# State-space scan, causal attention and routed experts with final norm

A Trainium2 kernel in Tile, and a series of changes to it. Each change is traced through the code, then its result is given.

The kernel takes four sequences of 256 tokens through a selective scan, causal attention with 16 heads, and a routed mixture of 16 experts with a shared expert, and ends with a layer norm. Python loops unroll the work. A ramp of 34 scan units finishes the scan of sequence 0, then 67 slots overlap heads, scans and jobs that `weave` advances one generator step at a time. Expert blocks 0 to 7 and most of the shared expert's work for sequences 2 and 3 are interleaved by a string of letters, blocks 40 to 46 run inside `tc.If`, and blocks 8 to 39 are computed behind it. The eight PSUM banks are lent out through one-slot pools, later also through the three slots of `gu_ps`, and through the rotating list `banks`. Data dependencies and slot releases order the engines, and `manual_schedule` keeps the written order of the code inside it on the compute engines.

## The inputs

The reference program's inputs, by name, type and shape:

~~~text
L0_attn_x: float32 [4, 256, 256]
L0_attn_W_in: float32 [1024, 256]
L0_attn_conv_w: float32 [512, 4]
L0_attn_conv_b: float32 [512]
L0_attn_W_x: float32 [160, 512]
L0_attn_W_dt: float32 [512, 128]
L0_attn_b_dt: float32 [512]
L0_attn_A_log: float32 [512, 16]
L0_attn_Dp: float32 [512]
L0_attn_W_out: float32 [256, 512]
L0_ffn_positions: int32 [2, 128]
L0_ffn_ln1_w: float32 [256]
L0_ffn_ln2_w: float32 [256]
L0_ffn_q_w: float32 [3072, 256]
L0_ffn_kv_w: float32 [4160, 256]
L0_ffn_o_w: float32 [256, 2048]
L0_ffn_gate_w: float32 [16, 256]
L0_ffn_w1: float32 [16, 352, 256]
L0_ffn_w2: float32 [16, 256, 176]
L0_ffn_sh_gu_w: float32 [704, 256]
L0_ffn_sh_down_w: float32 [256, 352]
~~~

## The kernel

This version passes the check below. Parts that the changes do not touch are left out, as marked.

~~~python
from contextlib import ExitStack
from itertools import chain
import concourse.bass as bass
import concourse.tile as tile
from concourse import mybir
from concourse.bass import ds, ts
from concourse.masks import make_causal_mask, make_identity
from concourse._compat import with_exitstack
F32 = mybir.dt.float32
I32 = mybir.dt.int32
AF = mybir.ActivationFunctionType
ALU = mybir.AluOpType
AX = mybir.AxisListType
PSUM = bass.MemoryType.PSUM
DRAM = bass.MemoryType.DRAM
P = 128
B, S, D = 4, 256, 256
T = B * S
NT = T // P
HT = T // 512
KD = D // P
DI = 512
NC = DI // P
NS = 16
DC = 4
BY_PE = (1,)
NH = 16
HG = 4
HD = 128
QHD = 192
NE, FI, TOPK = 16, 176, 4
SHI = 352
NRC = NE * FI // P
NSC = (SHI + P - 1) // P
NCH = NRC + NSC
LN_EPS, RMS_EPS = 1e-5, 1e-6
CAP = T
NB = (T * TOPK) // P + NE - 1
NB_ALL = (T * TOPK) // P + NE // 2
NB_EARLY = 8
assert NB_EARLY * P <= (B - 1) * S * TOPK - NE * (P - 1) + P - 1
PLANNED = [range(0, NB_EARLY), range(NB_EARLY, 2 * NB_EARLY), range(2 * NB_EARLY, NB_ALL), range(NB_ALL, NB)]
ROW = D + 2 * NE
FAR = 8191
NEG = -1e30
# ... lines 46 to 64 left out
):
    nc = tc.nc
    TB = S // P
    NP = NC // 2
    scale = QHD**-0.5
    const = ctx.enter_context(tc.tile_pool(name="const", bufs=1))
    state = ctx.enter_context(tc.tile_pool(name="state", bufs=1))
    small = ctx.enter_context(tc.tile_pool(name="small", bufs=3))
    dram = ctx.enter_context(tc.tile_pool(name="dram", bufs=1, space=DRAM))
    x1 = [state.tile([P, TB, D], F32, name=f"x1_{b}") for b in range(B)]
    rows = dram.tile([NE * CAP + P, ROW], F32, name="rows")
    results = [dram.tile([T, D], F32, name=f"results{i}") for i in range(2)]
    bc_dram = [dram.tile([2, NS, S], F32, name=f"bc_dram{b}") for b in range(B)]
    chan_sb = const.tile([P, NC, DC + 3 + NS], F32, name="chan_sb")
# ... lines 79 to 82 left out
    a_neg = const.tile([P, NC, NS], F32, name="a_neg")
    norms_sb = const.tile([P, 2, KD], F32, name="norms_sb")
    gate_sb = const.tile([P, KD, NE], F32, name="gate_sb")
    ident = const.tile([P, P], F32, name="ident")
    mask = const.tile([P, 3 * P], F32, name="mask")
    upper = const.tile([P, P], F32, name="upper")
    ones = const.tile([P, P], F32, name="ones")
    zeros = const.tile([P, ROW], F32, name="zeros")
    ranks = const.tile([P, TB, TOPK], F32, name="ranks")
    starts = const.tile([P, NE], F32, name="starts")
    dest = const.tile([P, NT], F32, name="dest")
    total = const.tile([P, NE], F32, name="total")
    minus_half = const.tile([P, NT], F32, name="minus_half")
    eps = const.tile([P, 1], F32, name="eps")
    sh_up = const.tile([P, NSC, 2, KD, P], F32, name="sh_up")
    sh_down = const.tile([P, NSC, D], F32, name="sh_down")
    w_o_sb = const.tile([P, NH, D], F32, name="w_o_sb")
    qk_in = ctx.enter_context(tc.tile_pool(name="qk_in", bufs=3))
    v_in = ctx.enter_context(tc.tile_pool(name="v_in", bufs=2))
    a_x = ctx.enter_context(tc.tile_pool(name="a_x", bufs=2))
    a_x2 = ctx.enter_context(tc.tile_pool(name="a_x2", bufs=2))
    a_qk = ctx.enter_context(tc.tile_pool(name="a_qk", bufs=3))
    a_v = ctx.enter_context(tc.tile_pool(name="a_v", bufs=2))
    a_p = ctx.enter_context(tc.tile_pool(name="a_p", bufs=3))
    a_xn = ctx.enter_context(tc.tile_pool(name="a_xn", bufs=2))
    r_tmp = ctx.enter_context(tc.tile_pool(name="r_tmp", bufs=1))
    a_at = ctx.enter_context(tc.tile_pool(name="a_at", bufs=10))
    r_xs = ctx.enter_context(tc.tile_pool(name="r_xs", bufs=2))
    e_w = ctx.enter_context(tc.tile_pool(name="e_w", bufs=NSC + 1))
    e_tmp = ctx.enter_context(tc.tile_pool(name="e_tmp", bufs=2))
    pq_ps = ctx.enter_context(tc.tile_pool(name="pq_ps", bufs=1, space=PSUM))
    px_ps = ctx.enter_context(tc.tile_pool(name="px_ps", bufs=1, space=PSUM))
    sc_ps = ctx.enter_context(tc.tile_pool(name="sc_ps", bufs=1, space=PSUM))
    pt_ps = ctx.enter_context(tc.tile_pool(name="pt_ps", bufs=1, space=PSUM))
    acc_ps = ctx.enter_context(tc.tile_pool(name="acc_ps", bufs=1, space=PSUM))
    gu_ps = None
    psum = ExitStack()
    da_ps = psum.enter_context(tc.tile_pool(name="da_ps", bufs=1, space=PSUM))
    h_ps = psum.enter_context(tc.tile_pool(name="h_ps", bufs=1, space=PSUM))
    mamba = ExitStack()
    m_w = mamba.enter_context(tc.tile_pool(name="m_w", bufs=1))
    m_x = mamba.enter_context(tc.tile_pool(name="m_x", bufs=2))
    m_keep = mamba.enter_context(tc.tile_pool(name="m_keep", bufs=1))
    m_two = mamba.enter_context(tc.tile_pool(name="m_two", bufs=2))
    m_tmp = mamba.enter_context(tc.tile_pool(name="m_tmp", bufs=4))
    m_bc = mamba.enter_context(tc.tile_pool(name="m_bc", bufs=2))
    m_s = mamba.enter_context(tc.tile_pool(name="m_s", bufs=3))
    m_hc = mamba.enter_context(tc.tile_pool(name="m_hc", bufs=2))
    w_in_sb = m_w.tile([P, 2 * NC, KD, P], F32, name="w_in_sb")
    w_x_sb = m_w.tile([P, NC, P + 2 * NS], F32, name="w_x_sb")
    w_dt_sb = m_w.tile([P, NC, P], F32, name="w_dt_sb")
    w_out_sb = m_w.tile([P, NC, D], F32, name="w_out_sb")
    taps = m_w.tile([P, NC, DC, P], F32, name="taps")
    xts = {}
    def load_x(b):
        xt = m_x.tile([P, KD, S], F32, tag="xt", name=f"xt{b}")
        nc.sync.dma_start(xt, x_t[:, :, ds(b * S, S)])
        xts[b] = xt
# ... lines 141 to 154 left out
    das = [da_ps.tile([P, 2, S], F32, name=f"da{i}") for i in range(2)]
# ... lines 156 to 180 left out
    def bank(shape, name):
        banks.append(banks.pop(0))
        return banks[-1][0].tile(shape, F32, tag=banks[-1][1], name=name)
    def transposed(srcs, which, dst, name):
        yield PE, 2 * P
        pt = bank([P, KD, S], f"tr{name}")
        for i, xn in enumerate(srcs):
            for k in range(KD):
                nc.tensor.transpose(pt[:, k, ts(i, P)], xn[:, ts(k, P)], ident)
        yield DVE, 2 * (S + OP)
        for k in range(KD):
            nc.vector.tensor_scalar_mul(dst[:, k, :], pt[:, k, :], norms_sb[:, which, k : k + 1])
    xnTs, p_os, x2s, x_nats, xns_of, xss, slots, soft = {}, {}, {}, {}, {}, {}, {}, {}
    OP, TINY = 60, 120
    PE, ACT, DVE, POOL, LATER = "PE", "ACT", "DVE", "POOL", "LATER"
    xcs, zss, deltas, us, ys, bcs = {}, {}, {}, {}, {}, {}
    def pair(pool, tag, b):
        return [pool.tile([P, 2, S], F32, tag=f"{tag}{p}", name=f"{tag}{b}_{p}") for p in range(NP)]
    def project(b, m, pt=None):
# ... lines 200 to 206 left out
        return pt
    def tap(acc, pt, p, j):
        for k in range(DC - 1):
            o = DC - 1 - k
            nc.vector.scalar_tensor_tensor(
                acc[:, j, o:], pt[:, j, 0 : S - o], conv_w(2 * p + j, k), acc[:, j, o:], ALU.mult, ALU.add
            )
    def last_tap(b, p, pt):
        acc = m_tmp.tile([P, 2, S], F32, tag="t", name=f"acc{b}_{p}")
# ... lines 216 to 219 left out
    def first_front():
# ... lines 221 to 225 left out
        dt, bc = sc_ps.tile([P, 2 * S], F32, tag="sc", name="dt"), pt_ps.tile([2 * NS, S], F32, tag="pt", name="bc")
        def warm(n):
            for _ in range(n):
                nc.tensor.matmul(dt[:, S:], zeros[:, 0:P], zeros[:, 0:S], start=True, stop=True)
        warm(8)
        pts = [project(0, 2 * p) for p in range(NP)]
        pzs = [project(0, NC), project(0, NC + 2, h_ps.tile([P, 2, S], F32, tag="h", name="z0_1"))]
# ... lines 233 to 247 left out
        dt_sb = m_keep.tile([P, S], F32, tag="dt_sb", name="dt_sb0")
        nc.scalar.copy(dt_sb, dt[:, 0:S])
        bc_sb = m_keep.tile([2 * NS, S], F32, tag="bc_sb", name="bc_sb0")
# ... lines 251 to 253 left out
        for p in range(NP):
            nc.vector.scalar_tensor_tensor(zs[p], zs[p], 1.0, pzs[p], ALU.add, ALU.mult)
        es, ws = ([m_tmp.tile([P, 2, S], F32, tag="t", name=f"{x}0_{p}") for p in range(NP)] for x in "ew")
        for p in range(NP):
            pts[p] = bank([P, 2, S], f"p_de0_{p}")
            for j in range(2):
                nc.tensor.matmul(pts[p][:, j, :], w_dt_sb[:, 2 * p + j, :], dt_sb, start=True, stop=True)
        for p in range(NP):
            for j in range(2):
                nc.scalar.activation(es[p][:, j, :], pts[p][:, j, :], AF.Abs, bias=b_dt(2 * p + j))
            nc.scalar.activation(es[p], es[p], AF.Exp, scale=-1.0)
            for j in range(2):
                nc.vector.tensor_scalar(
                    delta[p][:, j, :], pts[p][:, j, :], b_dt(2 * p + j), 0.0, ALU.add, ALU.max
                )
            nc.vector.tensor_scalar(ws[p], es[p], 1.0, -1.0, ALU.add, ALU.add)
            nc.vector.tensor_tensor(ws[p], es[p], ws[p], ALU.subtract)
            nc.vector.tensor_tensor(delta[p], delta[p], ws[p], ALU.add)
        for p in range(NP):
            nc.scalar.activation(es[p], es[p], AF.Ln, bias=1.0)
        for p in range(NP):
            nc.vector.tensor_tensor(delta[p], delta[p], es[p], ALU.add)
            nc.vector.tensor_tensor(u[p], delta[p], xc[p], ALU.mult)
            units[0][p].decay()
            units[0][p].feed()
        y_ps = [
            pool.tile([P, 2 * S], F32, tag=tag, name=f"y_ps{p}")
            for p, (pool, tag) in enumerate(((sc_ps, "sc"), (pt_ps, "pt")))
        ]
        for p in range(NP):
            for j in range(2):
                nc.scalar.mul(y[p][:, j, :], xc[p][:, j, :], d_skip(2 * p + j))
            nc.tensor.matmul(y_ps[p], ident, flat(y[p]), start=True, stop=False)
        next_x(0)
        return y_ps
    def turned_taps():
        for c in range(NC):
            for k in range(DC):
                nc.gpsimd.tensor_scalar(taps[:, c, k, :], ident, conv_w(c, k), None, ALU.mult)
    def conv_by_pe(b):
        xc = xcs[b] = pair(m_two, "xc", b)
        for p in range(NP):
# ... lines 296 to 298 left out
            xp = m_tmp.tile([P, 2, S], F32, tag="t", name=f"xp{b}_{p}")
# ... lines 300 to 310 left out
            acc = m_tmp.tile([P, 2, S], F32, tag="t", name=f"acc{b}_{p}")
# ... lines 312 to 316 left out
    def conv_steps(b):
        if b in BY_PE:
            return conv_by_pe(b)
        return conv_by_dve(b)
# ... lines 321 to 334 left out
    def delta_steps(b):
# ... lines 336 to 346 left out
        bc_sb = m_keep.tile([2 * NS, S], F32, tag="bc_sb", name=f"bc_sb{b}")
        nc.vector.tensor_copy(bc_sb, pt[0 : 2 * NS, 1, :])
        nc.sync.dma_start(bc_dram[b].rearrange("q n t -> (q n) t"), bc_sb)
        dt_sb = m_keep.tile([P, S], F32, tag="dt_sb", name=f"dt_sb{b}")
        nc.scalar.copy(dt_sb, pt[:, 0, :])
        delta = deltas[b] = pair(m_two, "de", b)
        es = [m_tmp.tile([P, 2, S], F32, tag="t", name=f"e{b}_{p}") for p in range(NP)]
# ... lines 354 to 365 left out
    def soft_steps(b):
        while b not in soft:
            yield LATER, 0
        xc, delta, es, ws = xcs[b], deltas[b], soft.pop(b), []
        u = us[b] = pair(m_two, "u", b)
        y = ys[b] = pair(m_two, "y", b)
        for p in range(NP):
            yield ACT, 2 * S
            nc.scalar.activation(es[p], es[p], AF.Exp, scale=-1.0)
        for p in range(NP):
            yield DVE, 2 * S + OP
            w = m_tmp.tile([P, 2, S], F32, tag="t", name=f"w{b}_{p}")
            nc.vector.tensor_scalar(w, es[p], 1.0, -1.0, ALU.add, ALU.add)
            yield ACT, 2 * S
            nc.gpsimd.tensor_tensor(w, es[p], w, ALU.subtract)
            ws.append(w)
            for j in range(2):
                nc.scalar.mul(y[p][:, j, :], xc[p][:, j, :], d_skip(2 * p + j))
        yield ACT, 10 * S
        for p in range(NP):
            nc.scalar.activation(es[p], es[p], AF.Ln, bias=1.0)
        for p in range(NP):
            yield POOL, 0
            nc.gpsimd.tensor_tensor(es[p], es[p], ws[p], ALU.add)
        for p in range(NP):
            yield DVE, 2 * S + OP
            nc.vector.tensor_tensor(delta[p], delta[p], es[p], ALU.add)
            yield POOL, 0
            nc.gpsimd.tensor_tensor(u[p], delta[p], xc[p], ALU.mult)
    def z_steps(b):
        zs = zss[b] = pair(m_keep, "zs", b)
        for p in range(NP):
            yield PE, 4 * S
            pt = project(b, NC + 2 * p)
            yield ACT, 2 * S
            nc.scalar.activation(zs[p], pt, AF.Tanh, scale=0.5)
# ... lines 402 to 404 left out
    def next_x(b):
        x_nats[b] = m_keep.tile([P, TB, D], F32, tag="xn", name=f"x_nat{b}")
# ... lines 407 to 410 left out
    class Unit:
        NB = 2
        def __init__(self, b, n, p):
            self.b, self.n, self.p, self.y_ps = b, n, p, None
            self.on_pool = b == 0 and (n * NP + p) % 3 == 2 and n < 11
            self.id = f"{b}_{n}_{p}"
        def load(self):
            b, n = self.b, self.n
            if n % self.NB == 0 and self.p == 0:
                bc = bcs[b, n // self.NB] = m_bc.tile([P, 2, self.NB, S], F32, tag="bc", name=f"bc{b}_{n}")
                for q in range(2):
                    nc.sync.dma_start(bc[:, q], bc_dram[b][q, n : n + self.NB, :].partition_broadcast(P))
        def of_bc(self, q):
            bc = bcs[self.b, self.n // self.NB]
            return bc[:, q, self.n % self.NB, :].unsqueeze(1).to_broadcast([P, 2, S])
        def decay(self):
            for j in range(2):
                nc.scalar.activation(
                    das[self.p][:, j, 1:],
                    deltas[self.b][self.p][:, j, 1:],
                    AF.Exp,
                    scale=a_neg[:, 2 * self.p + j, self.n : self.n + 1],
                )
        def feed(self):
            self.dbx = m_s.tile([P, 2, S], F32, tag="dbx", name=f"dbx{self.id}")
            nc.gpsimd.tensor_tensor(self.dbx, us[self.b][self.p], self.of_bc(0), ALU.mult)
        def scan(self):
            if self.on_pool:
                self.h = m_hc.tile([P, 2, S], F32, tag="hc", name=f"hc{self.id}")
            else:
                self.h = h_ps.tile([P, 2, S], F32, tag="h", name=f"h{self.id}")
            flat = lambda t: t.rearrange("p b s -> p (b s)")
            nc.vector.tensor_tensor_scan(flat(self.h), flat(das[self.p]), flat(self.dbx), 0.0, ALU.mult, ALU.add)
        def weigh(self):
            if self.on_pool:
                self.hc = self.h
            else:
                self.hc = m_hc.tile([P, 2, S], F32, tag="hc", name=f"hc{self.id}")
            (nc.gpsimd if self.on_pool else nc.vector).tensor_tensor(self.hc, self.h, self.of_bc(1), ALU.mult)
        def add(self):
            if self.y_ps is None:
                y = ys[self.b][self.p]
                nc.gpsimd.tensor_tensor(y, y, self.hc, ALU.add)
            else:
                nc.tensor.matmul(
                    self.y_ps[self.p],
                    ident,
                    self.hc.rearrange("p b s -> p (b s)"),
                    start=False,
                    stop=(self.n == NS - 1),
                )
    def end_steps(b, y_ps=None):
        yield POOL, 0
        y, zs = ys.pop(b), zss.pop(b)
        for p in range(NP):
            if y_ps is None:
                nc.gpsimd.tensor_tensor(y[p], y[p], zs[p], ALU.mult)
            else:
                nc.vector.tensor_tensor(y[p], y_ps[p].rearrange("p (b s) -> p b s", b=2), zs[p], ALU.mult)
        for i in range(TB):
            yield PE, 4 * D
            if i == 0:
                pt = bank([P, TB, D], f"p_out{b}")
            for c in range(NC):
                nc.tensor.matmul(
                    pt[:, i, :], y[c // 2][:, c % 2, ts(i, P)], w_out_sb[:, c, :], start=(c == 0), stop=(c == NC - 1)
                )
        yield DVE, 2 * D + OP
        nc.vector.tensor_tensor(pt, pt, x_nats.pop(b), ALU.add)
        yield DVE, 2 * D + 4 * TINY
        mv = small.tile([P, TB, 2], F32, tag="mv", name=f"mv{b}")
        for i in range(TB):
            st = small.tile([P, 6], F32, tag="st", name=f"st{b}_{i}")
            nc.vector.bn_stats(st, pt[:, i, :])
            nc.vector.bn_aggr(mv[:, i, :], st)
        yield POOL, 0
        rstd = small.tile([P, 2 * TB], F32, tag="rstd", name=f"rstd{b}")
        nc.gpsimd.tensor_scalar(rstd[:, 0:TB], mv[:, :, 1], 1.0 + RMS_EPS, RMS_EPS * LN_EPS, ALU.mult, ALU.add)
        nc.gpsimd.tensor_scalar(rstd[:, TB:], mv[:, :, 1], LN_EPS, None, ALU.add)
        nc.gpsimd.tensor_tensor(rstd, rstd, minus_half[:, 0 : 2 * TB], ALU.pow)
        yield DVE, 2 * (D + OP)
        xns = xns_of[b] = [a_xn.tile([P, D], F32, tag="xn", name=f"xn{b}_{i}") for i in range(TB)]
        for i in range(TB):
            nc.vector.tensor_scalar(xns[i], pt[:, i, :], mv[:, i, 0:1], rstd[:, i : i + 1], ALU.subtract, ALU.mult)
        yield DVE, 2 * (D + OP)
        for i in range(TB):
            nc.vector.tensor_scalar(
                x1[b][:, i, :], pt[:, i, :], mv[:, i, 0:1], rstd[:, TB + i : TB + i + 1], ALU.subtract, ALU.mult
            )
    def turn_steps(b):
        xnTs[b] = a_x.tile([P, KD, S], F32, tag="xnT", name=f"xnT{b}")
        yield from transposed(xns_of.pop(b), 0, xnTs[b], f"a{b}")
    parts = (slice(0, P), slice(P, 3 * P))
    wqks, wvs, vs = {}, {}, {}
    def load_v(b, g):
        wvs[b, g] = v_in.tile([P, KD * HG * HD], F32, tag="wv", name=f"wv{b}_{g}")
        nc.sync.dma_start(wvs[b, g], w_qkv[g][:, 2, :])
    class Values:
        def __init__(self, b, g, i):
            self.b, self.g, self.i = b, g, i
            if i == 0:
                vs[b, g] = a_v.tile([P, TB, HG * HD], F32, tag="v", name=f"v{b}_{g}")
            self.pt = pq_ps.tile([P, HG * HD], F32, tag="pq", name=f"pv{b}_{g}_{i}")
# ... lines 514 to 526 left out
    class Head:
        def __init__(self, b, hd):
            self.b, self.hd, self.id = b, hd, f"{b}_{hd}"
        def load(self):
            g, hh = divmod(self.hd, HG)
            self.w = qk_in.tile([P, 2, KD, HD], F32, tag="wqk", name=f"wqk{self.id}")
            nc.sync.dma_start(self.w.rearrange("p j k d -> p j (k d)"), w_qkv[g][:, 0:2, ts(hh, KD * HD)])
        def qk(self):
            self.pq = pq_ps.tile([P, 2, S], F32, tag="pq", name=f"pqk{self.id}")
# ... lines 536 to 540 left out
        def keep_qk(self):
            self.qk_sb = a_qk.tile([P, 2, S], F32, tag="qk", name=f"qk{self.id}")
            nc.scalar.copy(self.qk_sb, self.pq)
        def scores(self):
            qk, sc = self.qk_sb, sc_bank
            nc.tensor.matmul(sc[:, 0:P], qk[:, 0, 0:P], qk[:, 1, 0:P], start=True, stop=True)
            nc.tensor.matmul(sc[:, P : 3 * P], qk[:, 0, P:], qk[:, 1, :], start=True, stop=True)
        def least(self):
            self.pr = a_p.tile([P, 3 * P], F32, tag="pr", name=f"pr{self.id}")
            self.mx = small.tile([P, 2], F32, tag="mx", name=f"mx{self.id}")
# ... lines 551 to 561 left out
        def exps(self):
            self.sm = small.tile([P, 2], F32, tag="sm", name=f"sm{self.id}")
# ... lines 564 to 572 left out
        def parts_of_one(self):
            nc.vector.reciprocal(self.sm, self.sm)
        def norm(self):
            for j, cols in enumerate(parts):
                nc.scalar.mul(self.pr[:, cols], self.pr[:, cols], self.sm[:, j : j + 1])
        def turn(self):
            self.pt = pt_ps.tile([P, 3 * P], F32, tag="pt", name=f"pt{self.id}")
            for j in range(3):
                nc.tensor.transpose(self.pt[:, ts(j, P)], self.pr[:, ts(j, P)], ident)
        def keep_turned(self, engine):
            self.pT = a_p.tile([P, 3 * P], F32, tag="pT", name=f"pT{self.id}")
            (nc.scalar.copy if engine == "ACT" else nc.vector.tensor_copy)(self.pT, self.pt)
        def values(self):
            v, hh = vs[self.b, self.hd // HG], self.hd % HG
            self.av = pt_ps.tile([P, S], F32, tag="pt", name=f"av{self.id}")
            nc.tensor.matmul(self.av, v[:, 0, ts(hh, HD)], self.pT[:, 0:S], start=True, stop=False)
            nc.tensor.matmul(self.av[:, P:], v[:, 1, ts(hh, HD)], self.pT[:, S:], start=False, stop=True)
        def keep_values(self):
            self.at = a_at.tile([P, S], F32, tag="at", name=f"at{self.id}")
            nc.scalar.copy(self.at, self.av)
    heads = [Head(b, hd) for b in range(B) for hd in range(NH)]
    def out_steps(b, slot):
        for hd in range(NH):
# ... lines 596 to 598 left out
            if hd == 0:
                pt = p_os[b] = acc_ps.tile([P, TB, D], F32, tag="acc", name=f"p_o{b}")
# ... lines 601 to 610 left out
    def norm_steps(b):
        yield ACT, 2 * S
        pt = p_os.pop(b)
        ss = small.tile([P, TB], F32, tag="ss", name=f"ss{b}")
        xs = xss[b] = r_xs.tile([P, TB, ROW], F32, tag="xs", name=f"xs{b}")
# ... lines 616 to 618 left out
        rs = small.tile([P, TB], F32, tag="rs", name=f"rs2_{b}")
# ... lines 620 to 633 left out
    def keep(slot):
        while kept and kept[0][0] <= slot:
            b = kept.pop(0)[1]
            nc.sync.dma_start(results[0].rearrange("(p q) d -> p q d", p=P)[:, ts(b, TB), :], x1[b])
    def route_steps(b):
# ... lines 639 to 641 left out
        x2 = x2s[b] = a_x2.tile([P, KD, S], F32, tag="x2T", name=f"x2T{b}")
# ... lines 643 to 651 left out
        mx = small.tile([P, TB, 1], F32, tag="r_mx", name=f"r_mx{b}")
        nc.vector.tensor_reduce(mx, lg, AX.X, ALU.max)
        pe = small.tile([P, TB, NE + 8 - TOPK], F32, tag="r_pe", name=f"r_pe{b}")
# ... lines 655 to 659 left out
        top = small.tile([P, TB, 8], F32, tag="r_top", name=f"r_top{b}")
        rest = small.tile([P, TB, NE + 8 - TOPK], F32, tag="r_rest", name=f"r_rest{b}")
# ... lines 662 to 666 left out
        sel = small.tile([P, TB, NE], F32, tag="r_sel", name=f"r_sel{b}")
# ... lines 668 to 676 left out
        cs = small.tile([P, TB, NE], F32, tag="r_cs", name=f"r_cs{b}")
# ... lines 678 to 691 left out
        rsm = small.tile([P, TB, 1], F32, tag="r_sm", name=f"r_sm{b}")
# ... lines 693 to 698 left out
        oh = r_tmp.tile(full, F32, tag="r_oh", name=f"r_oh{b}")
# ... lines 700 to 704 left out
        slot = small.tile([P, TB, TOPK], I32, tag="r_slot", name=f"r_slot{b}")
# ... lines 706 to 731 left out
    def shared_steps(b):
        acts = []
        def chunk(c):
            yield PE, 4 * S
            x2 = x2s[b]
            if b == B - 1 and c == NSC - 1:
                gu = sc_bank.rearrange("p (j s) -> p j s", j=2)
            else:
                gu = bank([P, 2, S], f"gus{b}_{c}")
            for j in range(2):
                for k in range(KD):
                    nc.tensor.matmul(
                        gu[:, j, :], sh_up[:, c, j, k, :], x2[:, k, :], start=(k == 0), stop=(k == KD - 1)
                    )
            yield ACT, S
            th = e_tmp.tile([P, S], F32, tag="th", name=f"ths{b}_{c}")
            nc.scalar.activation(th, gu[:, 0, :], AF.Tanh, scale=0.5)
            yield DVE, 2 * (S + OP)
            nc.vector.scalar_tensor_tensor(th, th, 1.0, gu[:, 0, :], ALU.add, ALU.mult)
            if b in LATE:
                if c == 0:
                    late_sb = v_in.tile([P, KD * HG * HD], F32, tag="wv", name=f"late{b}")
                    late[b] = [late_sb[:, ts(i, S)] for i in range(NSC)]
                act = late[b][c]
            else:
                act = e_w.tile([P, S], F32, tag="act", name=f"acts{b}_{c}")
            nc.vector.scalar_tensor_tensor(act, th, 0.5, gu[:, 1, :], ALU.mult, ALU.mult)
            acts.append(act)
        def total():
            for i in range(TB):
                yield PE, 3 * D
                if i == 0:
                    acc = bank([P, TB, D], f"acc_s{b}")
                for c in range(NSC):
                    nc.tensor.matmul(
                        acc[:, i, :], acts[c][:, ts(i, P)], sh_down[:, c, :], start=(c == 0), stop=(c == NSC - 1)
                    )
            yield DVE, 2 * D + OP
            nc.vector.tensor_tensor(x1[b], x1[b], acc, ALU.add)
            kept.append((now + 2, b))
        return [*(chunk(c) for c in range(NSC)), *([] if b in LATE else [total()])]
# ... lines 773 to 794 left out
    def plan_steps(early):
# ... lines 796 to 799 left out
        nb8 = b_c.tile([P, NE, T // P], F32, tag="nb8", name=f"nb8_{early}")
# ... lines 801 to 806 left out
        nb = small.tile([P, NE], F32, tag="p_nb", name=f"nb{early}")
        nc.vector.tensor_reduce(nb, nb8, AX.X, ALU.add)
        cum = small.tile([P, 1 + NE], F32, tag="p_cum", name=f"cum{early}")
# ... lines 810 to 812 left out
        else:
            left = small.tile([P, NE], F32, tag="p_left", name="left")
# ... lines 815 to 818 left out
        for g in PLANNED[0:1] if early else PLANNED[1:]:
# ... lines 820 to 827 left out
            x = small.tile([P, n_of], F32, tag=f"p_x{s}", name=f"p_x{s}")
            nc.vector.tensor_reduce(x, seen[:, :, 1:], AX.X, ALU.add)
            nc.vector.tensor_scalar(expert_at[s], x, float(NE - 1), None, ALU.min)
            if early:
                at = b_c.tile(full, F32, name="p_at")
            else:
                at = a_v.tile([P, TB, HG * HD], F32, tag="v", name=f"p_at{s}").rearrange("p i d -> p (i d)")
# ... lines 835 to 866 left out
    def load_block(s):
        row = registers("r", s, mybir.EngineType.SP)
        if s < NB_ALL:
            xb = b_x.tile([P, ROW], F32, tag="xb", name=f"xb{s}")
        else:
            xb = r_xs.tile([P, TB, ROW], F32, tag="xs", name=f"xb{s}")[:, 0, :]
        nc.sync.dma_start(xb, rows[ds(row, P), :])
        xbs[s] = xb
    def places(s):
        t = small.tile([P, 2, NE], F32, tag="b_t", name=f"b_t{s}")
# ... lines 877 to 882 left out
        dw = b_d.tile([P, 2], F32, tag="b_dw", name=f"b_dw{s}")
        nc.vector.tensor_reduce(dw, t, AX.X, ALU.add)
        to = b_d.tile([P, 1], I32, tag="b_to", name=f"b_to{s}")
        nc.vector.tensor_scalar(to, dw[:, 0:1], -1.0, float(FAR), ALU.mult, ALU.add)
        dws[s] = (dw, to)
    def gate_up(s):
        xb = xbs[s]
        pt = pt_ps.tile([P, KD, P], F32, tag="pt", name=f"xbt{s}")
        for k in range(KD):
            nc.tensor.transpose(pt[:, k, :], xb[:, ts(k, P)], ident)
        xT = b_t.tile([P, KD, P], F32, tag="t", name=f"xT{s}")
        nc.vector.tensor_tensor(xT, pt, norms_sb[:, 1, :].unsqueeze(2).to_broadcast([P, KD, P]), ALU.mult)
        yield
        x = registers("x", s, mybir.EngineType.PE)
        x_of[s] = x
        gu = gu_ps.tile([P, 2, FI], F32, tag="gu", name=f"gu{s}")
        for k in range(KD):
            nc.tensor.matmul(
                gu,
                xT[:, k, :],
                w1[:, ds(x, 1), k::KD, :].rearrange("p x j f -> p (x j) f"),
                start=(k == 0),
                stop=(k == KD - 1),
            )
        th = e_tmp.tile([P, FI], F32, tag="th", name=f"thb{s}")
        nc.scalar.activation(th, gu[:, 0, :], AF.Tanh, scale=0.5)
        nc.vector.scalar_tensor_tensor(th, th, 1.0, gu[:, 0, :], ALU.add, ALU.mult)
        act = acts[s % len(acts)]
        nc.vector.scalar_tensor_tensor(act[:, 0:FI], th, 0.5, gu[:, 1, :], ALU.mult, ALU.mult)
        yield
    def down(s):
# ... lines 914 to 920 left out
        aT = b_t.tile([P, 2, P], F32, tag="t", name=f"aT{s}")
# ... lines 922 to 925 left out
        yb = pool.tile([P, D], F32, tag=tag, name=f"yb{s}")
# ... lines 927 to 931 left out
        ys = a_at.tile([P, S], F32, tag="at", name=f"ys{s}")
# ... lines 933 to 941 left out
        )
        xbs.pop(s)
        yield
    def last_norms():
        held = w1.rearrange("p e j f -> p (e j f)")[:, 0 : 3 * NT * D].rearrange("p (k q d) -> p k q d", k=3, q=NT)
        def load_sum(k, n):
            for q in range(0, NT, n):
                nc.sync.dma_start(
                    held[:, k, ds(q, n), :], results[k].rearrange("(p q) d -> p q d", p=P)[:, ds(q, n), :]
                )
        load_sum(0, NT // 2)
        load_sum(1, TB)
        mv = const.tile([P, NT, 2], F32, name="mv2")
        rstd = const.tile([P, NT], F32, name="rstd2")
        shift = const.tile([P, NT], F32, name="shift")
        nc.scalar.activation(rstd[:, 0:1], eps, AF.Sqrt)
        accs = {}
        for j, b in enumerate(LATE):
            for i in range(TB):
                pool, tag = (gu_ps, "gu") if j * TB + i < 3 else (pt_ps, "pt")
                acc = accs[b * TB + i] = pool.tile([P, D], F32, tag=tag, name=f"acc{b}_{i}")
                for c in range(NSC):
                    nc.tensor.matmul(acc, late[b][c][:, ts(i, P)], sh_down[:, c, :], start=(c == 0), stop=False)
        def put(q, engine, queue):
            o = held[:, 2, q, :]
            src, r = accs[q], rstd[:, q : q + 1]
            if engine == ACT:
                nc.scalar.activation(o, src, AF.Identity, bias=shift[:, q : q + 1], scale=r)
            else:
                nc.vector.tensor_scalar(o, src, mv[:, q, 0:1], r, ALU.subtract, ALU.mult)
            queue.dma_start(out[ts(q, P), :], o)
        def roots(b):
            q = ts(b, TB)
            nc.vector.reciprocal(rstd[:, q], rstd[:, q])
        def shifts(b):
            q = ts(b, TB)
            nc.vector.scalar_tensor_tensor(shift[:, q], mv[:, q, 0], -1.0, rstd[:, q], ALU.mult, ALU.mult)
        for b in range(B):
            q = ts(b, TB)
            if b in LATE:
                for k in range(2):
                    for i in range(TB):
                        nc.tensor.matmul(accs[b * TB + i], ident, held[:, k, b * TB + i, :], start=False, stop=(k == 1))
            else:
                pool, tag = ((px_ps, "px"), (pq_ps, "pq"))[b]
                acc = pool.tile([P, TB, D], F32, tag=tag, name=f"acc{b}")
                for k in range(2):
                    nc.tensor.matmul(
                        acc.rearrange("p i d -> p (i d)"),
                        ident,
                        held[:, k, q, :].rearrange("p i d -> p (i d)"),
                        start=(k == 0),
                        stop=(k == 1),
                    )
                for i in range(TB):
                    accs[b * TB + i] = acc[:, i, :]
            for i in range(TB):
                st = small.tile([P, 6], F32, tag="st", name=f"st2_{b}_{i}")
                nc.vector.bn_stats(st, accs[b * TB + i])
                nc.vector.bn_aggr(mv[:, b * TB + i, :], st)
                if b and i == 0:
                    roots(b - 1)
                    shifts(b - 1)
            nc.scalar.activation(rstd[:, q], mv[:, q, 1], AF.Sqrt, bias=eps)
            if b:
                for i in range(TB):
# ... lines 1008 to 1011 left out
        put(NT - 2, ACT, nc.scalar)
    def blocks(first, end):
        n = NB_EARLY if first < NB_EARLY else 2
        for s in range(first, min(first + n, end)):
            load_block(s)
        yield
        if first < NB_EARLY:
            for s in range(first, end):
                places(s)
            yield
        ups, downs = {}, {}
        for s in range(first, end + 3):
            if s + n < end:
                load_block(s + n)
            if s < end:
                ups[s] = gate_up(s)
                next(ups[s])
                if s >= NB_EARLY:
                    places(s)
                yield
            if first + 1 <= s <= end:
                next(ups.pop(s - 1))
                yield
            if s >= first + 3:
                next(downs.pop(s - 3))
                yield
            if first + 2 <= s <= end + 1:
                downs[s - 2] = down(s - 2)
                next(downs[s - 2])
                yield
    xbs, x_of, dws = {}, {}, {}
    first_blocks = blocks(0, NB_EARLY)
    def in_bank(steps, free):
        while True:
            kept, banks[:] = banks[:], free
            piece = next(steps, None)
            free[:], banks[:] = banks, kept
            if piece is None:
                return
            yield piece
    N_U = NS * NP
    AHEAD = 8
    units = [[Unit(b, n, p) for n in range(NS) for p in range(NP)] for b in range(B)]
    def drain(*gens):
        for g in gens:
            for _ in g:
                pass
# ... lines 1059 to 1062 left out
    class Job:
        def __init__(self, slot, steps, urgent=False, slots=1, behind=None):
            self.slot, self.steps, self.urgent, self.slots, self.behind = slot, steps, urgent, slots, behind
            self.next, self.since, self.lag = None, 0, 0
        def may_begin(self, row):
            return self.slot <= now and (self.behind is None or self.behind in routed) and (
                self.urgent or not any(j.urgent and j.slot <= now + self.slots for j in row)
            )
    budget = {PE: 0, ACT: 0, DVE: 0}
    def weave(*engines, lag=1, free=False, other=0):
        for name, row in work.items():
            while row:
                job = at_work.get(name) or next((j for j in row if j.may_begin(row)), None)
                if job is None:
                    break
                at_work[name] = job
                if job.next is None or job.next[0] == LATER:
                    job.next = next(job.steps, ())
                if job.next:
                    engine, cost = job.next
                    job.since += 1
                    if engine not in engines or engine in (ACT, DVE, POOL) and job.since <= job.lag:
                        break
                    if not free and not job.urgent and budget.get(engine, 0) < 0:
                        break
                    if engine in budget:
                        budget[engine] -= cost
                    job.next = next(job.steps, ())
                    job.lag, job.since = (lag if engine == PE else other if job.next and job.next[0] != engine else 0), 0
                if job.next:
                    if engine == DVE and job.next[0] == DVE:
                        continue
                    break
                row.remove(job)
                del at_work[name]
    def drain_all():
        for row in work.values():
            drain(*(job.steps for job in row))
            row.clear()
        at_work.clear()
# ... lines 1103 to 1107 left out
    N_RAMP = N_U + 2
    compute = {mybir.EngineType.PE, mybir.EngineType.DVE, mybir.EngineType.Activation, mybir.EngineType.Pool}
    def begin(b):
# ... lines 1111 to 1122 left out
        if b == B - 1:
            work["px"].append(Job(b * NH + 8, plan_steps(1), False, 1, b - 1))
        work["acc"].append(at(0, out_steps(b, slot_of)))
    with tc.manual_schedule(engines=compute):
        turned_taps()
        y_ps = first_front()
        for u in units[0]:
            u.y_ps = y_ps
        stream[4].load()
        work["px"] += [Job(0, conv_steps(1)), Job(0, delta_steps(1))]
        work["soft"].append(Job(0, soft_steps(1)))
        for i, u in enumerate(stream[:N_RAMP]):
            if i == N_U - 2:
                drain_all()
            if i == N_U:
                banks[:] = [(px_ps, "px"), (pq_ps, "pq")]
                end = end_steps(0, y_ps)
                next(end)
                next(end)
                sc_bank = sc_ps.tile([P, 512], F32, tag="sc", name="sc_bank")
                for _ in range(TB):
                    next(end)
            if i % 4 == 0 and i:
                stream[i + 4].load()
            if i == 6:
                nc.sync.dma_start(
                    results[1].rearrange("(p i) d -> p i d", p=P), zeros[:, 0:D].unsqueeze(1).to_broadcast([P, NT, D])
                )
                nc.sync.dma_start(w_o_sb, w_o)
                for c in range(NSC):
                    nc.sync.dma_start(sh_up[:, c], w_up[NRC + c])
                nc.sync.dma_start(sh_down, w_down[:, NRC:, :])
            n = stream[i + 2]
            u.scan()
            n.feed()
            weave(PE, ACT, POOL, lag=1, free=True, other=2)
            u.weigh()
            n.decay()
            u.add()
            weave(PE, ACT, DVE, lag=1, free=True, other=2)
        turn = turn_steps(0)
        while 0 not in xns_of:
            next(end)
        next(turn)
        next(turn)
        drain(end, turn)
        del stream[:N_RAMP]
        load = iter(())
        values = None
        budget.update({PE: 0, ACT: 0, DVE: 0})
        banks[:] = [(px_ps, "px")]
        for now in range(B * NH + 3):
            b, hd = divmod(now, NH)
            if hd == 0 and b < B:
                begin(b)
            if now == (B - 1) * NH:
                mamba.close()
                psum.close()
                gu_ps = ctx.enter_context(tc.tile_pool(name="gu_ps", bufs=3, space=PSUM))
                b_c = ctx.enter_context(tc.tile_pool(name="b_c", bufs=1))
                b_x = ctx.enter_context(tc.tile_pool(name="b_x", bufs=NB_EARLY))
                b_t = ctx.enter_context(tc.tile_pool(name="b_t", bufs=4))
                b_d = ctx.enter_context(tc.tile_pool(name="b_d", bufs=NB_EARLY))
                w1 = b_c.tile([P, NE, 2 * KD, FI], F32, name="w1")
                w2 = b_c.tile([P, NE, 2, D], F32, name="w2")
                acts = [b_c.tile([P, 2 * P], F32, name=f"actb{i}") for i in range(2)]
                past = {g.start: b_c.tile([P, len(g), 1 + NE], F32, name=f"past{g.start}") for g in PLANNED}
                edges = b_c.tile([P, 2, T // P], F32, name="edges")
                numbers = b_c.tile([P, NB], F32, name="numbers")
                used = b_c.tile([P, NE + 1], F32, name="used")
                first = b_c.tile([P, 1], F32, name="first")
                expert_at, row_at = (
                    {g.start: b_c.tile([P, len(g)], I32, name=f"{x}_at{g.start}") for g in PLANNED} for x in ("expert", "row")
                )
                n_blocks = b_c.tile([P, 1], I32, name="n_blocks")
# ... lines 1198 to 1269 left out
            if u1:
                u1.weigh()
            if h2:
                h2.values()
            weave(PE, ACT, POOL)
            if h1:
                h1.parts_of_one()
            weave(ACT, DVE, POOL)
            if h2:
                h2.keep_values()
            if n1:
                n1.decay()
            if u1:
# ... lines 1283 to 1287 left out
            if u2:
                u2.scan()
                n2.feed()
                u2.weigh()
                n2.decay()
                u2.add()
# ... lines 1294 to 1297 left out
        scattered = scatter_steps(b, 0)
        free = [(acc_ps, "acc")]
        main_blocks = blocks(NB_EARLY, NB_ALL)
        shared = in_bank(chain(*shared_steps(b - 1), *shared_steps(b)), free)
        steps = {"b": first_blocks, "m": main_blocks, "c": chained, "p": planned, "r": scattered, "s": shared}
        for x in "ccccbbbbccbbbcbccbbbcbbcbcbbbcbccbbcbrpbpssppbbbsbbbbussbbbbppbbbsbbbbbbssbssssssbms":
            if x == "u":
                free.append((px_ps, "px"))
            elif x == "r":
                drain(steps[x])
            else:
                next(steps[x], None)
        drain(*(steps[x] for x in "bcpr"))
        banks[:] = [(px_ps, "px"), (pq_ps, "pq")]
    n = nc.values_load(
# ... lines 1313 to 1316 left out
    )
    with tc.If(n > NB_ALL):
        drain(blocks(NB_ALL, NB))
    with tc.manual_schedule(engines=compute):
        for x in "ssm":
            next(steps[x], None)
        drain(shared, main_blocks)
        last_norms()
def _layouts(i):
    import numpy as np
    f32 = np.float32
    def up(rows):
        return rows.reshape(-1, P, KD, P).transpose(0, 3, 2, 1)
    def padded(rows):
        return np.concatenate([rows, np.zeros((NSC * P - SHI, rows.shape[1]), f32)])
    x = i["L0_attn_x"].reshape(T, D)
    cols = [i["L0_attn_conv_w"]]
# ... lines 1334 to 1366 left out
def kernel(**inputs):
# ... lines 1368 to 1375 left out
    for name, a in _layouts(given).items():
        a = _np.ascontiguousarray(a)
        arrays[f"in_{name}_dram"] = a
        args.append(nc.dram_tensor(f"in_{name}_dram", a.shape, _mybir.dt.from_np(a.dtype), kind="ExternalInput").ap())
    args.append(nc.dram_tensor("out_0_dram", (T, D), _mybir.dt.float32, kind="ExternalOutput").ap())
# ... lines 1381 to 1385 left out
~~~

## The check

Each version is built for the chip and then run in the instruction-level simulator with its race detector on. The run must end, and the outputs must be finite and agree with the reference within bounds. A version can fail by a data race (a PSUM bank conflict among them), a semaphore race, a deadlock, NaN or inf, wrong values, a read of memory that it has not written, or a refusal by the build. The simulator fills memory that was never written with NaN and refuses most reads of bytes that still belong to an earlier tile. Tile gives a tile its slot at its first write; tiles of one tag take their slots in the order in which the code first writes them, while other ready work may be reordered; a deadlock over slots is found when the kernel is built.

## Change 1, to the kernel above

This one passes the check and is taken as given; a later change starts from it.

~~~diff
--- before.py
+++ after.py
@@ -497,6 +497,51 @@
             nc.vector.tensor_scalar(
                 x1[b][:, i, :], pt[:, i, :], mv[:, i, 0:1], rstd[:, TB + i : TB + i + 1], ALU.subtract, ALU.mult
             )
+    def first_end(y_ps):
+        y, zs, x_nat = ys.pop(0), zss.pop(0), x_nats.pop(0)
+        pt = acc_ps.tile([P, TB, D], F32, tag="acc", name="p_out0")
+        def weigh(p):
+            nc.vector.tensor_tensor(y[p], y_ps[p].rearrange("p (b s) -> p b s", b=2), zs[p], ALU.mult)
+        def half(p):
+            for i in range(TB):
+                for j in range(2):
+                    c = 2 * p + j
+                    nc.tensor.matmul(
+                        pt[:, i, :], y[p][:, j, ts(i, P)], w_out_sb[:, c, :], start=False, stop=(i == TB - 1 and c == NC - 1)
+                    )
+        nc.tensor.matmul(
+            pt.rearrange("p i d -> p (i d)"), ident, x_nat.rearrange("p i d -> p (i d)"), start=True, stop=False
+        )
+        yield
+        weigh(0)
+        yield
+        half(0)
+        weigh(1)
+        half(1)
+        yield
+        mv = small.tile([P, TB, 2], F32, tag="mv", name="mv0")
+        for i in range(TB):
+            st = small.tile([P, 6], F32, tag="st", name=f"st0_{i}")
+            nc.vector.bn_stats(st, pt[:, i, :])
+            nc.vector.bn_aggr(mv[:, i, :], st)
+        rstd = small.tile([P, 2 * TB], F32, tag="rstd", name="rstd0")
+        nc.gpsimd.tensor_scalar(rstd[:, 0:TB], mv[:, :, 1], 1.0 + RMS_EPS, RMS_EPS * LN_EPS, ALU.mult, ALU.add)
+        nc.gpsimd.tensor_scalar(rstd[:, TB:], mv[:, :, 1], LN_EPS, None, ALU.add)
+        nc.gpsimd.tensor_tensor(rstd, rstd, minus_half[:, 0 : 2 * TB], ALU.pow)
+        yield
+        xns = [a_xn.tile([P, D], F32, tag="xn", name=f"xn0_{i}") for i in range(TB)]
+        for i in range(TB):
+            nc.vector.tensor_scalar(xns[i], pt[:, i, :], mv[:, i, 0:1], rstd[:, i : i + 1], ALU.subtract, ALU.mult)
+        xnTs[0] = a_x.tile([P, KD, S], F32, tag="xnT", name="xnT0")
+        turned = transposed(xns, 0, xnTs[0], "a0")
+        next(turned)
+        next(turned)
+        for i in range(TB):
+            nc.vector.tensor_scalar(
+                x1[0][:, i, :], pt[:, i, :], mv[:, i, 0:1], rstd[:, TB + i : TB + i + 1], ALU.subtract, ALU.mult
+            )
+        drain(turned)
+        yield
     def turn_steps(b):
         xnTs[b] = a_x.tile([P, KD, S], F32, tag="xnT", name=f"xnT{b}")
         yield from transposed(xns_of.pop(b), 0, xnTs[b], f"a{b}")
~~~

## Change 2, on top of change 1

~~~diff
--- before.py
+++ after.py
@@ -193,6 +193,7 @@
     xnTs, p_os, x2s, x_nats, xns_of, xss, slots, soft = {}, {}, {}, {}, {}, {}, {}, {}
     OP, TINY = 60, 120
     PE, ACT, DVE, POOL, LATER = "PE", "ACT", "DVE", "POOL", "LATER"
+    LOGS = "LOGS"
     xcs, zss, deltas, us, ys, bcs = {}, {}, {}, {}, {}, {}
     def pair(pool, tag, b):
         return [pool.tile([P, 2, S], F32, tag=f"{tag}{p}", name=f"{tag}{b}_{p}") for p in range(NP)]
@@ -267,12 +268,15 @@
                     delta[p][:, j, :], pts[p][:, j, :], b_dt(2 * p + j), 0.0, ALU.add, ALU.max
                 )
             nc.vector.tensor_scalar(ws[p], es[p], 1.0, -1.0, ALU.add, ALU.add)
-            nc.vector.tensor_tensor(ws[p], es[p], ws[p], ALU.subtract)
-            nc.vector.tensor_tensor(delta[p], delta[p], ws[p], ALU.add)
-        for p in range(NP):
-            nc.scalar.activation(es[p], es[p], AF.Ln, bias=1.0)
-        for p in range(NP):
-            nc.vector.tensor_tensor(delta[p], delta[p], es[p], ALU.add)
+            (nc.gpsimd if p else nc.vector).tensor_tensor(ws[p], es[p], ws[p], ALU.subtract)
+            if p == 0:
+                nc.vector.tensor_tensor(delta[p], delta[p], ws[p], ALU.add)
+        for p in range(NP):
+            nc.scalar.activation(pts[p], es[p], AF.Ln, bias=1.0)
+        for p in range(NP):
+            if p:
+                nc.vector.tensor_tensor(delta[p], delta[p], ws[p], ALU.add)
+            nc.vector.tensor_tensor(delta[p], delta[p], pts[p], ALU.add)
             nc.vector.tensor_tensor(u[p], delta[p], xc[p], ALU.mult)
             units[0][p].decay()
             units[0][p].feed()
@@ -381,7 +385,7 @@
             ws.append(w)
             for j in range(2):
                 nc.scalar.mul(y[p][:, j, :], xc[p][:, j, :], d_skip(2 * p + j))
-        yield ACT, 10 * S
+        yield LOGS, 10 * S
         for p in range(NP):
             nc.scalar.activation(es[p], es[p], AF.Ln, bias=1.0)
         for p in range(NP):
@@ -925,9 +929,10 @@
             past[group_of(s).start][:, s - group_of(s).start, 0:NE].unsqueeze(1).to_broadcast([P, 2, NE]),
             ALU.mult,
         )
-        dw = b_d.tile([P, 2], F32, tag="b_dw", name=f"b_dw{s}")
+        pool, tag = (b_d, "b") if s < NB_ALL else (small, "x")
+        dw = pool.tile([P, 2], F32, tag=f"{tag}_dw", name=f"b_dw{s}")
         nc.vector.tensor_reduce(dw, t, AX.X, ALU.add)
-        to = b_d.tile([P, 1], I32, tag="b_to", name=f"b_to{s}")
+        to = pool.tile([P, 1], I32, tag=f"{tag}_to", name=f"b_to{s}")
         nc.vector.tensor_scalar(to, dw[:, 0:1], -1.0, float(FAR), ALU.mult, ALU.add)
         dws[s] = (dw, to)
     def gate_up(s):
@@ -1000,7 +1005,7 @@
         rstd = const.tile([P, NT], F32, name="rstd2")
         shift = const.tile([P, NT], F32, name="shift")
         nc.scalar.activation(rstd[:, 0:1], eps, AF.Sqrt)
-        accs = {}
+        accs, whole = {}, {}
         for j, b in enumerate(LATE):
             for i in range(TB):
                 pool, tag = (gu_ps, "gu") if j * TB + i < 3 else (pt_ps, "pt")
@@ -1179,16 +1184,18 @@
         for i, u in enumerate(stream[:N_RAMP]):
             if i == N_U - 2:
                 drain_all()
+                end = first_end(y_ps)
+                next(end)
             if i == N_U:
                 banks[:] = [(px_ps, "px"), (pq_ps, "pq")]
-                end = end_steps(0, y_ps)
-                next(end)
-                next(end)
                 sc_bank = sc_ps.tile([P, 512], F32, tag="sc", name="sc_bank")
-                for _ in range(TB):
-                    next(end)
             if i % 4 == 0 and i:
                 stream[i + 4].load()
+            if i == 1:
+                late_tiles = [zeros[:, 0:1], w_o_sb[:, 0, 0:1], sh_down[:, 0, 0:1]]
+                late_tiles += [sh_up[:, c, 0, 0, 0:1] for c in range(NSC)]
+                for t in late_tiles:
+                    nc.scalar.copy(t, zeros[:, 1:2])
             if i == 6:
                 nc.sync.dma_start(
                     results[1].rearrange("(p i) d -> p i d", p=P), zeros[:, 0:D].unsqueeze(1).to_broadcast([P, NT, D])
@@ -1201,16 +1208,17 @@
             u.scan()
             n.feed()
             weave(PE, ACT, POOL, lag=1, free=True, other=2)
+            if i == N_U - 1:
+                next(end)
             u.weigh()
             n.decay()
+            if i >= N_U:
+                next(end)
             u.add()
-            weave(PE, ACT, DVE, lag=1, free=True, other=2)
-        turn = turn_steps(0)
-        while 0 not in xns_of:
-            next(end)
-        next(turn)
-        next(turn)
-        drain(end, turn)
+            if i == N_U - 1:
+                next(end)
+            weave(PE, ACT, DVE, LOGS, lag=1, free=True, other=2)
+        drain(end)
         del stream[:N_RAMP]
         load = iter(())
         values = None
@@ -1324,6 +1332,7 @@
                 h2.keep_values()
             if n1:
                 n1.decay()
+            weave(LOGS)
             if u1:
                 u1.add()
             if h1:
@@ -1363,7 +1372,7 @@
     with tc.If(n > NB_ALL):
         drain(blocks(NB_ALL, NB))
     with tc.manual_schedule(engines=compute):
-        for x in "ssm":
+        for x in "sssmss":
             next(steps[x], None)
         drain(shared, main_blocks)
         last_norms()
~~~

The change ends the first sequence with `first_end` inside the ramp, writes its `Ln` results to `pts`, adds a `LOGS` stage, and moves late blocks' `dw` and `to` to `small`. Two things are to be checked: whether each `weigh(p)` in `first_end` follows the last add into `y_ps[p]`, and whether `small`'s three slots suffice for `x_dw` and `x_to` between `places` and `down`.

`N_U` is 32 and units come in the order of `units`, so entries 30 and 31 are the last to add into `y_ps[0]` and `y_ps[1]`. At `i == N_U - 2` the first `next(end)` only seeds `pt` from `x_nat`, and `u.add()` of that turn ends `y_ps[0]`. At `i` 31 the `next(end)` ahead of `u.weigh()` runs `weigh(0)`, and the one behind `u.add()` runs `half(0)`, `weigh(1)` and `half(1)`. Units of sequence 1 have `y_ps` `None`. Each `weigh(p)` reads a finished sum.

Blocks 40 to 46 use `small`. `places(s)` is traced at turn `s`; `down(s)` starts at turn `s + 2` and takes its second step at `s + 3`, behind `places(s + 3)`. Four blocks' tiles thus meet `bufs=3`, and the fourth's first write waits for the first's release. The blocks inside `tc.If` stand outside `manual_schedule`, so `down(s)`, whose pair is `dws[s]`, can go ahead of the waiting `tensor_reduce`. It needs nothing from `places(s + 3)`, so the slots recycle without a circle.

Verdict: it passes the check.

Result: the version passed the check.

## Change 3, on top of change 2

~~~diff
--- before.py
+++ after.py
@@ -1027,24 +1027,32 @@
             q = ts(b, TB)
             nc.vector.scalar_tensor_tensor(shift[:, q], mv[:, q, 0], -1.0, rstd[:, q], ALU.mult, ALU.mult)
         for b in range(B):
-            q = ts(b, TB)
-            if b in LATE:
-                for k in range(2):
-                    for i in range(TB):
-                        nc.tensor.matmul(accs[b * TB + i], ident, held[:, k, b * TB + i, :], start=False, stop=(k == 1))
-            else:
+            if b not in LATE:
                 pool, tag = ((px_ps, "px"), (pq_ps, "pq"))[b]
                 acc = pool.tile([P, TB, D], F32, tag=tag, name=f"acc{b}")
-                for k in range(2):
-                    nc.tensor.matmul(
-                        acc.rearrange("p i d -> p (i d)"),
-                        ident,
-                        held[:, k, q, :].rearrange("p i d -> p (i d)"),
-                        start=(k == 0),
-                        stop=(k == 1),
-                    )
+                whole[b] = acc.rearrange("p i d -> p (i d)")
                 for i in range(TB):
                     accs[b * TB + i] = acc[:, i, :]
+        idle = acc_ps.tile([P, TB, D], F32, tag="acc", name="idle")
+        for _ in range(4):
+            nc.tensor.matmul(idle[:, 0, :], zeros[:, 0:P], zeros[:, 0:D], start=True, stop=True)
+        def add_sum(k, b):
+            if b in LATE:
+                for i in range(TB):
+                    nc.tensor.matmul(accs[b * TB + i], ident, held[:, k, b * TB + i, :], start=False, stop=(k == 1))
+            else:
+                nc.tensor.matmul(
+                    whole[b],
+                    ident,
+                    held[:, k, ts(b, TB), :].rearrange("p i d -> p (i d)"),
+                    start=(k == 0),
+                    stop=(k == 1),
+                )
+        for b in range(B):
+            add_sum(0, b)
+        for b in range(B):
+            q = ts(b, TB)
+            add_sum(1, b)
             for i in range(TB):
                 st = small.tile([P, 6], F32, tag="st", name=f"st2_{b}_{i}")
                 nc.vector.bn_stats(st, accs[b * TB + i])
@@ -1354,7 +1362,7 @@
         main_blocks = blocks(NB_EARLY, NB_ALL)
         shared = in_bank(chain(*shared_steps(b - 1), *shared_steps(b)), free)
         steps = {"b": first_blocks, "m": main_blocks, "c": chained, "p": planned, "r": scattered, "s": shared}
-        for x in "ccccbbbbccbbbcbccbbbcbbcbcbbbcbccbbcbrpbpssppbbbsbbbbussbbbbppbbbsbbbbbbssbssssssbms":
+        for x in "ccccbbbbccbbbcbccbbbcbbcbcbbbcbccbbcbrpbpssppbbbsbbbbussbbbbppbbbsbbbbbbssbssssssb":
             if x == "u":
                 free.append((px_ps, "px"))
             elif x == "r":
@@ -1372,7 +1380,7 @@
     with tc.If(n > NB_ALL):
         drain(blocks(NB_ALL, NB))
     with tc.manual_schedule(engines=compute):
-        for x in "sssmss":
+        for x in "ssssmss":
             next(steps[x], None)
         drain(shared, main_blocks)
         last_norms()
~~~

The change adds the first summand of every batch before any second summand in `last_norms`, writes an `idle` tile, and moves one shared step and the start of `main_blocks` behind `tc.If`. Two things are to be checked: whether tiles of `shared` left open across `tc.If` leave its blocks enough slots, and whether every `accs` group keeps its partial sum between `add_sum(0, b)` and `add_sum(1, b)`.

`free` starts with `acc` and gains px at `u`, after three `s`. `shared` chains three chunks each for sequences 2 and 3, and a chunk stops three times. The string now holds 14 `s`: step 13 finishes the fourth chunk, and step 14 writes `gus3_1` into px and stops at `yield ACT, S`.

`banks[:] = [(px_ps, "px"), (pq_ps, "pq")]` then hands px, `bufs=1`, to blocks 40 to 46 in `tc.If`, which is scheduled as one unit. The products that release `gus3_1` need `ths3_1`, first written by the `Tanh` behind the If. Tag `th` is also written by `gate_up` inside the If, as `thb40` to `thb46`, so `ths3_1` must come after them. The If waits for px, px for the products, the products for `ths3_1`, and `ths3_1` for the If.

In `last_norms` the six sum tiles lie in separate banks of `gu`, `pt`, `px` and `pq`. A `start` clears only its own bank, by the Trainium skill's PSUM page. Those partial sums are safe, but the circle already stops the build.

Verdict: it deadlocks.

Result: the version deadlocked.

~~~text
DeadlockException: Deadlock detected!
Tile actt40_5567 (needed by I-5479, BassTileConditionalBlock from kernel.py::1380) is waiting for a slot of tag 'px' of pool 'px_ps' (bufs=1); all of that tag's slots are held by gus3_1_5466.
If the tiles on a line above must be live at the same time, raise bufs= for their tag or give some of them another tag.
  line 1443, in kernel: with _tile.TileContext(nc) as tc:
~~~

## Change 4, to the kernel above

~~~diff
--- before.py
+++ after.py
@@ -1300,7 +1300,7 @@
         main_blocks = blocks(NB_EARLY, NB_ALL)
         shared = in_bank(chain(*shared_steps(b - 1), *shared_steps(b)), free)
         steps = {"b": first_blocks, "m": main_blocks, "c": chained, "p": planned, "r": scattered, "s": shared}
-        for x in "ccccbbbbccbbbcbccbbbcbbcbcbbbcbccbbcbrpbpssppbbbsbbbbussbbbbppbbbsbbbbbbssbssssssbms":
+        for x in "ccccbbbbccbbbcbccbbbcbbcbcbbbcbccbbcbrpbpssppbbbsbbbbussbbbbppbbbsbbbbbbssbssssssbm":
             if x == "u":
                 free.append((px_ps, "px"))
             elif x == "r":
@@ -1318,7 +1318,7 @@
     with tc.If(n > NB_ALL):
         drain(blocks(NB_ALL, NB))
     with tc.manual_schedule(engines=compute):
-        for x in "ssm":
+        for x in "sssmss":
             next(steps[x], None)
         drain(shared, main_blocks)
         last_norms()
~~~

The change drops the last `s` from the interleaving string before `tc.If` and replaces `"ssm"` by `"sssmss"` after it. Two things are to be checked: whether the `gu` bank of the `shared` chunk open at `tc.If` stays untouched until its `Tanh` and products have read it, and whether `th` in `e_tmp` has a free slot wherever `shared` and `main_blocks` now write it.

`shared` chains three chunks each for sequences 2 and 3, and each chunk stops at PE, ACT and DVE. The string now holds 14 `s`. `free` alternates between `acc` and px after `u`, so step 11 puts `gus3_0` in `acc`, and step 14 puts `gus3_1` in px and stops at `yield ACT, S`. Its `Tanh` and products are steps 15 and 16, behind `tc.If`. In front of the If, `banks[:] = [(px_ps, "px"), (pq_ps, "pq")]` offers px, a single slot, first to blocks 40 to 46. The bank is kept for `gus3_1`, so the If has to wait for those products.

`e_tmp` has two `th` slots, and `ths3_0` was last read in step 13. A slot is free, but first writes of one tag keep the code's order: `thb40` to `thb46` from `gate_up` inside the If come before `ths3_1`. The `Tanh` therefore waits for the If, the products for the `Tanh`, px for the products, and the If for px. The If is scheduled as one unit, so no part of it can break the circle.

Verdict: it deadlocks.

Result: the version deadlocked.

~~~text
DeadlockException: Deadlock detected!
Tile actt40_5582 (needed by I-5494, BassTileConditionalBlock from kernel.py::1318) is waiting for a slot of tag 'px' of pool 'px_ps' (bufs=1); all of that tag's slots are held by gus3_1_5460.
If the tiles on a line above must be live at the same time, raise bufs= for their tag or give some of them another tag.
  line 1381, in kernel: with _tile.TileContext(nc) as tc:
~~~

## Change 5, on top of change 2

~~~diff
--- before.py
+++ after.py
@@ -268,15 +268,12 @@
                     delta[p][:, j, :], pts[p][:, j, :], b_dt(2 * p + j), 0.0, ALU.add, ALU.max
                 )
             nc.vector.tensor_scalar(ws[p], es[p], 1.0, -1.0, ALU.add, ALU.add)
-            (nc.gpsimd if p else nc.vector).tensor_tensor(ws[p], es[p], ws[p], ALU.subtract)
-            if p == 0:
-                nc.vector.tensor_tensor(delta[p], delta[p], ws[p], ALU.add)
-        for p in range(NP):
-            nc.scalar.activation(pts[p], es[p], AF.Ln, bias=1.0)
-        for p in range(NP):
-            if p:
-                nc.vector.tensor_tensor(delta[p], delta[p], ws[p], ALU.add)
-            nc.vector.tensor_tensor(delta[p], delta[p], pts[p], ALU.add)
+            nc.vector.tensor_tensor(ws[p], es[p], ws[p], ALU.subtract)
+            nc.vector.tensor_tensor(delta[p], delta[p], ws[p], ALU.add)
+        for p in range(NP):
+            nc.scalar.activation(es[p], es[p], AF.Ln, bias=1.0)
+        for p in range(NP):
+            nc.vector.tensor_tensor(delta[p], delta[p], es[p], ALU.add)
             nc.vector.tensor_tensor(u[p], delta[p], xc[p], ALU.mult)
             units[0][p].decay()
             units[0][p].feed()
@@ -1027,24 +1024,32 @@
             q = ts(b, TB)
             nc.vector.scalar_tensor_tensor(shift[:, q], mv[:, q, 0], -1.0, rstd[:, q], ALU.mult, ALU.mult)
         for b in range(B):
-            q = ts(b, TB)
-            if b in LATE:
-                for k in range(2):
-                    for i in range(TB):
-                        nc.tensor.matmul(accs[b * TB + i], ident, held[:, k, b * TB + i, :], start=False, stop=(k == 1))
-            else:
+            if b not in LATE:
                 pool, tag = ((px_ps, "px"), (pq_ps, "pq"))[b]
                 acc = pool.tile([P, TB, D], F32, tag=tag, name=f"acc{b}")
-                for k in range(2):
-                    nc.tensor.matmul(
-                        acc.rearrange("p i d -> p (i d)"),
-                        ident,
-                        held[:, k, q, :].rearrange("p i d -> p (i d)"),
-                        start=(k == 0),
-                        stop=(k == 1),
-                    )
+                whole[b] = acc.rearrange("p i d -> p (i d)")
                 for i in range(TB):
                     accs[b * TB + i] = acc[:, i, :]
+        idle = acc_ps.tile([P, TB, D], F32, tag="acc", name="idle")
+        for _ in range(4):
+            nc.tensor.matmul(idle[:, 0, :], zeros[:, 0:P], zeros[:, 0:D], start=True, stop=True)
+        def add_sum(k, b):
+            if b in LATE:
+                for i in range(TB):
+                    nc.tensor.matmul(accs[b * TB + i], ident, held[:, k, b * TB + i, :], start=False, stop=(k == 1))
+            else:
+                nc.tensor.matmul(
+                    whole[b],
+                    ident,
+                    held[:, k, ts(b, TB), :].rearrange("p i d -> p (i d)"),
+                    start=(k == 0),
+                    stop=(k == 1),
+                )
+        for b in range(B):
+            add_sum(0, b)
+        for b in range(B):
+            q = ts(b, TB)
+            add_sum(1, b)
             for i in range(TB):
                 st = small.tile([P, 6], F32, tag="st", name=f"st2_{b}_{i}")
                 nc.vector.bn_stats(st, accs[b * TB + i])
~~~

The change returns the `Ln` step of `first_front` to writing `es` in place with all additions on the vector engine, and makes `last_norms` add all first summands before any second, after matmuls into `idle`. Two things are to be checked: whether `delta[p]` receives `ws[p]` and the logarithm in `es[p]` once each, and whether `idle`, `px` and `pq` tiles find their slots released.

For each `p`, the `tensor_scalar` with `ALU.add, ALU.max` sets `delta[p]` to the positive part. `ws[p]` becomes `es[p]` plus one minus one, then `es[p]` minus that, and the same pass adds it to `delta[p]`. The next loop's `Ln` rewrites `es[p]` as ln(1 + `es[p]`), and the last loop adds it. Both values of `p` get one addition of each. The in-place `Ln` stands behind the two vector reads of the old `es[p]`, and the tracked write-after-read dependency orders it.

`idle`, `acc0` and `acc1` use `acc`, `px` and `pq`, with one slot each. The string before `tc.If` holds 15 `s`: step 14 writes `gus3_1` into px, and step 15 writes its `th`. The two products left write that `th` and a slice of `late_sb`, both already placed, so they can go ahead of the If and release px to it. `drain(shared, main_blocks)` then precedes `last_norms()`. Readers of the shared and block tiles are thus traced earlier and wait for nothing in it, so the three slots come free.

Verdict: it passes the check.

Result: the version passed the check.

## Change 6, on top of change 2

~~~diff
--- before.py
+++ after.py
@@ -1027,24 +1027,32 @@
             q = ts(b, TB)
             nc.vector.scalar_tensor_tensor(shift[:, q], mv[:, q, 0], -1.0, rstd[:, q], ALU.mult, ALU.mult)
         for b in range(B):
-            q = ts(b, TB)
-            if b in LATE:
-                for k in range(2):
-                    for i in range(TB):
-                        nc.tensor.matmul(accs[b * TB + i], ident, held[:, k, b * TB + i, :], start=False, stop=(k == 1))
-            else:
+            if b not in LATE:
                 pool, tag = ((px_ps, "px"), (pq_ps, "pq"))[b]
                 acc = pool.tile([P, TB, D], F32, tag=tag, name=f"acc{b}")
-                for k in range(2):
-                    nc.tensor.matmul(
-                        acc.rearrange("p i d -> p (i d)"),
-                        ident,
-                        held[:, k, q, :].rearrange("p i d -> p (i d)"),
-                        start=(k == 0),
-                        stop=(k == 1),
-                    )
+                whole[b] = acc.rearrange("p i d -> p (i d)")
                 for i in range(TB):
                     accs[b * TB + i] = acc[:, i, :]
+        idle = acc_ps.tile([P, TB, D], F32, tag="acc", name="idle")
+        for _ in range(4):
+            nc.tensor.matmul(idle[:, 0, :], zeros[:, 0:P], zeros[:, 0:D], start=True, stop=True)
+        def add_sum(k, b):
+            if b in LATE:
+                for i in range(TB):
+                    nc.tensor.matmul(accs[b * TB + i], ident, held[:, k, b * TB + i, :], start=False, stop=(k == 1))
+            else:
+                nc.tensor.matmul(
+                    whole[b],
+                    ident,
+                    held[:, k, ts(b, TB), :].rearrange("p i d -> p (i d)"),
+                    start=(k == 0),
+                    stop=(k == 1),
+                )
+        for b in range(B):
+            add_sum(0, b)
+        for b in range(B):
+            q = ts(b, TB)
+            add_sum(1, b)
             for i in range(TB):
                 st = small.tile([P, 6], F32, tag="st", name=f"st2_{b}_{i}")
                 nc.vector.bn_stats(st, accs[b * TB + i])
@@ -1372,7 +1380,7 @@
     with tc.If(n > NB_ALL):
         drain(blocks(NB_ALL, NB))
     with tc.manual_schedule(engines=compute):
-        for x in "sssmss":
+        for x in "ssssmss":
             next(steps[x], None)
         drain(shared, main_blocks)
         last_norms()
~~~

The change makes `last_norms` add every batch's first summand before any second, after four matmuls into `idle`, and lets `shared` take one more step before `main_blocks` resumes after `tc.If`. Two things are to be checked: whether the `start` and `stop` flags in `add_sum` keep each partial sum across interleaved groups, and whether `idle` takes the `acc` slot only after its previous tile's last read.

The `LATE` sums sit in three `gu` slots and in `pt`, `acc0` in px, `acc1` in pq, and `idle` in `acc`: seven tiles, each padded to a whole bank. A `LATE` group opens with `start=(c == 0)` and continues with `start=False`; the others open with `start=(k == 0)`. By the Trainium skill's PSUM page a first matmul clears the written bits of its own bank only, so neither `idle` nor another group's `start` touches a waiting sum. `add_sum(1, b)` finds its bits set and adds, and `bn_stats` follows it.

The 15 `s` before `tc.If` leave `gus3_1` in px with its `th` written. The products need no new tile, so they can go before the If and release px. Behind the If, four `s` finish `shared`, and `drain(shared, main_blocks)` finishes the blocks before `last_norms()`. The reads of `acc` tiles from that work, such as step 13's of `gus3_0`, precede `idle` in the code and depend on nothing in `last_norms`. The one slot is released before `idle` takes it.

Verdict: it passes the check.

Result: the version passed the check.
